# A change to a kernel

A Trainium2 kernel in raw Bass for eight cores. Each change is traced through the code before it is run; then its result is given, and at the end why.

## The inputs

From the reference program:

~~~python
kernel_name = 'mk_seq_preln_d2_jaxref_r8_445b5a'
~~~

The reference program's inputs, by name, type and shape, before any split over the cores:

~~~text
L0_attn_x: float32 [2, 2048, 128]
L0_attn_w_qkv: float32 [128, 384]
L0_attn_w_proj: float32 [128, 128]
L0_attn_b_proj: float32 [128]
L0_ffn_w_gate: float32 [352, 128]
L0_ffn_w_up: float32 [352, 128]
L0_ffn_w_down: float32 [128, 352]
L1_attn_la_wqs: float32 [16, 128, 64]
L1_attn_la_wks: float32 [16, 128, 64]
L1_attn_la_wvs: float32 [16, 128, 64]
L1_attn_la_pw: float32 [1024, 128]
L1_attn_la_pb: float32 [128]
L1_attn_la_g: float32 [128]
L1_attn_la_b: float32 [128]
L1_attn_lf_w1: float32 [128, 512]
L1_attn_lf_b1: float32 [512]
L1_attn_lf_w2: float32 [512, 128]
L1_attn_lf_b2: float32 [128]
L1_attn_lf_g: float32 [128]
L1_attn_lf_b: float32 [128]
L1_attn_sa_wqs: float32 [16, 128, 64]
L1_attn_sa_wks: float32 [16, 128, 64]
L1_attn_sa_wvs: float32 [16, 128, 64]
L1_attn_sa_pw: float32 [1024, 128]
L1_attn_sa_pb: float32 [128]
L1_attn_sa_g: float32 [128]
L1_attn_sa_b: float32 [128]
L1_attn_pf_w1: float32 [128, 512]
L1_attn_pf_b1: float32 [512]
L1_attn_pf_w2: float32 [512, 128]
L1_attn_pf_b2: float32 [128]
L1_attn_pf_g: float32 [128]
L1_attn_pf_b: float32 [128]
L1_ffn_Wqkv: float32 [6, 128, 3072]
L1_ffn_q_scale: float32 [6, 64]
L1_ffn_k_scale: float32 [6, 64]
L1_ffn_Wo: float32 [6, 1024, 128]
L1_ffn_ln_g: float32 [6, 128]
L1_ffn_ln_b: float32 [6, 128]
L1_ffn_W1: float32 [6, 128, 682]
L1_ffn_b1: float32 [6, 682]
L1_ffn_W2: float32 [6, 341, 128]
L1_ffn_b2: float32 [6, 128]
~~~

## The kernel

This version passes the check below. Parts that the changes do not touch are left out, as marked.

~~~python
from contextlib import ExitStack
import concourse.bass as bass
from concourse import mybir
from concourse.alu_op_type import AluOpType as ALU
import numpy as np
F32 = mybir.dt.float32
BF16 = mybir.dt.bfloat16
ACT = mybir.ActivationFunctionType
AX = mybir.AxisListType
P = 128
D = 128
BATCH, SEQ = 2, 2048
NCORES = 8
CPB = NCORES // BATCH
NT = SEQ // P
NTB = NT
CH = 4
NC = NT // CH
CW = CH * P
EPS = 1e-5
W32 = 32
NWIN = SEQ // W32
NTD = 6
EARLY = 2
LOOKBACK = 34
WPT = P // W32
# ... lines 27 to 29 left out
NPART = 3
PAIRS = ((0, 0), (0, 1), (1, 0), (1, 1), (0, 2), (2, 0))
HALF = 64
MROW = 32
HPG = 4
NG0 = H0 // HPG
QC = 512
H, HD = 16, 64
INNER = H * HD
HP = H // 2
# ... lines 40 to 47 left out
def upto(i, per=1, extra=0):
    return max((i + 1) * per + extra, 0)
# ... lines 50 to 54 left out
class Kit:
# ... lines 56 to 59 left out
    def sb(self, name, shape, dt=F32):
        return self.ctx.enter_context(self.nc.sbuf_tensor(self.tag + name, shape, dt))
    def ps(self, name, shape, dt=F32):
        return self.ctx.enter_context(self.nc.psum_tensor(self.tag + name, shape, dt))
    def sem(self, name):
        self.sems.append(self.nc.alloc_semaphore(name=self.tag + name))
        return self.sems[-1]
# ... lines 67 to 82 left out
        block = ctx.enter_context(nc.Block())
        @block.sync
        def _(sp):
            fetch(sp, stores, stored)
            fetch(sp, loads, loaded)
# ... lines 88 to 94 left out
        block = ctx.enter_context(nc.Block())
        @block.scalar
        def _(act):
            act.wait_ge(momented, 1)
            nc.scalar.activation(sd[:, :], mv[:, :, 1], ACT.Sqrt, bias=eps[:, 0:1]).then_inc(rooted, 1)
        @block.vector
        def _(dve):
            nc.vector.memset(eps[:, :], EPS)
            if add:
                nc.vector.tensor_tensor(out=X[:, 0:nt, :], in0=X[:, 0:nt, :], in1=Y[:, 0:nt, :], op=ALU.add)
                dve.drain()
            for t in range(nt):
                nc.vector.bn_stats(st[:, t, :], X[:, t, :])
            dve.drain()
            for t in range(nt):
                nc.vector.bn_aggr(mv[:, t, :], st[:, t, :])
            dve.drain().then_inc(momented, 1)
            dve.wait_ge(rooted, 1)
            nc.vector.reciprocal(rs[:, :], sd[:, :])
            dve.drain()
            for t in range(nt):
                nc.vector.tensor_scalar(Y[:, t, :], X[:, t, :], mv[:, t, 0:1], rs[:, t:t + 1], ALU.subtract, ALU.mult)
# ... lines 117 to 119 left out
        def _(dve):
            nc.vector.tensor_tensor(out=X[:, 1:NTD, :], in0=X[:, 1:NTD, :], in1=Y[:, 1:NTD, :], op=ALU.add)
def store_pass(nc, X, out, stored):
    with nc.Block() as block:
        @block.sync
        def _(sp):
            sp.dma_start(out.rearrange("(t p) f -> p t f", p=P), X[:, 1:NTD, :]).then_inc(stored, 16)
            sp.wait_ge(stored, 16)
def window_pass(nc, R, w, const, prefetch):
    W = W32
    with ExitStack() as ctx:
        k = Kit(nc, ctx, "C_a_")
        xs = k.sb("xs", [P, 2, P])
        qT = k.sb("qT", [P, HP, P])
# ... lines 134 to 141 stand in the diff
        pS = k.ps("pS", [P, 2, 512])
        pO = k.ps("pO", [P, 2, 512])
# ... lines 144 to 150 stand in the diff
        @block.sync
        def _(sp):
            fetch(sp, prefetch, fetched)
        x_bank, y_bank = pS[:, 1, HP * W:HP * W + P], pS[:, 0, HP * W:HP * W + D]
        S4 = pS[:, :, 0:HP * W].rearrange("p r (h w) -> p r h w", w=W)
        @block.tensor
        def _(pe):
            def x_transpose(t):
                pe.wait_ge(x_s, upto(t - 1))
                pe.wait_ge(shifted, upto(min(t - 3, NT - 1)))
                nc.tensor.transpose(x_bank, R[:, t, :], const["ident"][:, :]).then_inc(x_T, 1)
            def features(t, c):
                if c == 0:
                    pe.wait_ge(x_s, upto(t))
                pe.wait_ge(t_sb, upto(t, 4, c - 5))
                for i in range(4):
                    col = (c * 4 + i) * P
                    last = nc.tensor.matmul(pt[:, c % 2, i * P:(i + 1) * P], w["wqk"][:, col:col + P], xs[:, t % 2, :],
                                            start=True, stop=True)
                last.then_inc(t_ps, 1)
            def scores(t, r):
                if r == 0:
                    pe.wait_ge(t_sb, upto(t, 4))
                    pe.wait_ge(shifted, upto(t - 1))
                    pe.wait_ge(x_s, upto(min(t + 2, NT - 1)))
                    pe.wait_ge(y_sb, upto(t - 2))
                for i in range(HP):
                    for q in range(WPT):
                        lo = W * q
                        last = nc.tensor.matmul(pS[lo:lo + W, r, i * W:(i + 1) * W], qT[64 * r:64 * r + 64, i, lo:lo + W],
                                                kT[64 * r:64 * r + 64, i, lo:lo + W], start=True, stop=True,
                                                skip_group_check=True)
# ... lines 183 to 196 stand in the diff
                for c in range(2):
                    pe.wait_ge(v_sb, upto(t - 1, 2, c - 1))
                    nc.tensor.matmul(pv[:, c, :], xs[:, t % 2, :], w["wv"][:, c * 512:(c + 1) * 512],
                                     start=True, stop=True).then_inc(v_ps, 1)
            def project(t):
                pe.wait_ge(o_sb, upto(t))
                pe.wait_ge(y_sb, upto(t - 1))
                pe.wait_ge(shifted, upto(min(t + 1, NT - 1)))
                for i in range(HP):
                    last = nc.tensor.matmul(y_bank, oT[:, i, :], w["wo"][:, i, :], start=(i == 0), stop=(i == HP - 1))
                last.then_inc(y_ps, 1)
            x_transpose(0)
            for t in range(NT + 3):
                now, one, two, three = (has(t - i, NT) for i in range(4))
                for c in range(4):
                    if one:
                        features(t - 1, c)
                    if c == 1 and three:
                        project(t - 3)
                if has(t + 1, NT):
# ... lines 217 to 219 left out
                if one:
                    scores(t - 1, 0)
                    scores(t - 1, 1)
                if two:
                    attend(t - 2)
        @block.scalar
        def _(act):
            for t in range(NT + 2):
                now, one, two = has(t, NT), has(t - 1, NT), has(t - 2, NT)
                if one:
                    for c in range(4):
                        act.wait_ge(t_ps, upto(t - 1, 4, c - 3))
                        if c == 0:
# ... lines 233 to 246 stand in the diff
                        act.wait_ge(v_ps, upto(t, 2, c - 1))
                        nc.scalar.copy(v[:, t % 4, c * 512:(c + 1) * 512], pv[:, c, :]).then_inc(v_sb, 1)
                if one:
                    act.wait_ge(shifted, upto(t - 1))
                    act.wait_ge(scaled, upto(t - 2))
                    nc.scalar.activation(pr[:, :], z[:, :], ACT.Exp, scale=1.0 / 8.0).then_inc(exped, 1)
                if two:
                    act.wait_ge(o_ps, upto(t - 2))
# ... lines 255 to 263 stand in the diff
                dve.wait_ge(x_T, upto(t))
                dve.wait_ge(v_ps, upto(t - 2, 2))
                dve.wait_ge(t_ps, upto(t - 2, 4))
                nc.vector.tensor_copy(xs[:, t % 2, :], x_bank).then_inc(x_s, 1)
            x_copy(0)
            for t in range(NT + 3):
                one, three = has(t - 1, NT), has(t - 3, NT)
                if three:
                    dve.wait_ge(y_ps, upto(t - 3))
                    nc.vector.tensor_tensor(out=R[:, t - 3, :], in0=R[:, t - 3, :], in1=y_bank, op=ALU.add).then_inc(y_sb, 1)
                if has(t + 1, NT):
                    x_copy(t + 1)
                if one:
                    dve.wait_ge(scored, upto(t - 1))
# ... lines 278 to 280 left out
                    for r in range(2):
                        last = nc.vector.tensor_tensor(
                            out=z[:, r * HP * W:(r + 1) * HP * W].rearrange("p (h w) -> p h w", w=W),
                            in0=S4[:, r], in1=bcast(mx[:, r * HP:(r + 1) * HP], W), op=ALU.subtract)
                    last.then_inc(shifted, 1)
                    nc.vector.tensor_tensor(out=R[:, t - 1, :], in0=R[:, t - 1, :], in1=w["pb"][:, :], op=ALU.add)
                    dve.wait_ge(exped, upto(t - 1))
                    flat = [a[:, :].rearrange("p (h w) -> p h w", w=W) for a in (pr, pn)]
                    nc.vector.tensor_reduce(sm[:, :], flat[0], AX.X, ALU.add)
                    dve.drain()
                    nc.vector.reciprocal(rs[:, :], sm[:, :])
                    dve.drain()
                    nc.vector.tensor_tensor(out=flat[1], in0=flat[0], in1=bcast(rs[:, :], W), op=ALU.mult).then_inc(scaled, 1)
                    dve.drain()
# ... lines 295 to 302 stand in the diff
    dve.drain()
    for i in range(n):
        last = nc.vector.bn_aggr(mv[:, i, :], st[:, i, :])
    return last
def normalise(nc, dve, out, src, mv, sd, rs, n=CH):
    nc.vector.reciprocal(rs[:, 0:n], sd[:, 0:n])
    dve.drain()
    for i in range(n):
        last = nc.vector.tensor_scalar(out[:, i, :], src[:, i, :], mv[:, i, 0:1], rs[:, i:i + 1],
                                       ALU.subtract, ALU.mult)
    return last
def relu_pass(nc, tag, R, w, const, prefetch=(), n_chunks=NC, ch=CH, plain=None):
    AHEAD = min(3, n_chunks)
    NJ = F1 // P
    with ExitStack() as ctx:
# ... lines 318 to 328 left out
        pa = k.ps("pa", [P, CW])
        ph = k.ps("ph", [P, NJ, CW])
        py = k.ps("py", [P, CW])
# ... lines 332 to 338 left out
        block = ctx.enter_context(nc.Block())
        @block.sync
        def _(sp):
            fetch(sp, prefetch, fetched)
            if plain is not None:
                for c in range(n_chunks):
                    tiles = slice(c * ch, (c + 1) * ch)
                    sp.wait_ge(finished, upto(c))
                    sp.dma_start(plain[:, tiles, :], R[:, tiles, :]).then_inc(stored, 16)
                sp.wait_ge(stored, 16 * n_chunks)
# ... lines 349 to 353 left out
        def _(pe):
            def step(c, p):
                one = has(c - 1, n_chunks)
                if one:
                    pe.wait_ge(x_T, upto(c - 1))
                    for j in range(NJ):
                        pe.wait_ge(h_sb, upto(c - 2, NJ, j - NJ + 1))
                        nc.tensor.matmul(ph[:, j, 0:ch * P], w["w1"][:, j * P:(j + 1) * P], x1T[:, 1 - p, :],
                                         start=True, stop=True).then_inc(h_ps, 1)
                if has(c, n_chunks):
                    pe.wait_ge(x1_sb, upto(c))
                    pe.wait_ge(x_T, upto(c - 1))
                    for i in range(ch):
                        last = nc.tensor.transpose(pa[:, i * P:(i + 1) * P], x1[:, c % (AHEAD + 1), i, :], const["ident"][:, :])
                    last.then_inc(x_ps, 1)
                if one:
                    pe.wait_ge(h_sb, upto(c - 1, NJ))
                    pe.wait_ge(y_in, upto(c - 2))
                    for i in range(ch):
                        for j in range(NJ):
                            last = nc.tensor.matmul(py[:, i * P:(i + 1) * P], hT[:, j, i * P:(i + 1) * P],
                                                    w["w2"][:, j, :], start=(j == 0), stop=(j == NJ - 1))
                    last.then_inc(y_ps, 1)
            lagged(n_chunks, 2, 1, step)
        @block.scalar
        def _(act):
            def first_root(c):
                act.wait_ge(momented, upto(c))
                nc.scalar.activation(sd[:, 0, :], mv[:, 0, :, 1], ACT.Sqrt, bias=const["eps"][:, 0:1]).then_inc(rooted, 1)
            for c in range(AHEAD):
                first_root(c)
            def step(c, p):
                if has(c - 1, n_chunks):
                    act.wait_ge(y_ps, upto(c - 2))
                    for j in range(NJ):
                        act.wait_ge(h_ps, upto(c - 1, NJ, j - NJ + 1))
                        nc.scalar.activation(hT[:, j, :], ph[:, j, 0:ch * P], ACT.Relu, bias=w["b1"][:, j:j + 1]).then_inc(h_sb, 1)
                if has(c - 2, n_chunks):
                    act.wait_ge(momented2, upto(c - 2))
                    nc.scalar.activation(sd[:, 1, :], mv[:, 1, :, 1], ACT.Sqrt, bias=const["eps"][:, 0:1]).then_inc(rooted2, 1)
                if has(c + 1, n_chunks) and c + 1 >= AHEAD:
                    first_root(c + 1)
                if has(c, n_chunks):
                    act.wait_ge(x_ps, upto(c))
                    act.wait_ge(h_ps, upto(c - 2, NJ))
                    nc.scalar.copy(x1T[:, p, :], pa[:, 0:ch * P]).then_inc(x_T, 1)
            lagged(n_chunks, 2, 2, step)
# ... lines 401 to 427 left out
        def _(pool):
            def first_gain(c):
                pool.wait_ge(n_sb, upto(c))
                pool.wait_ge(y_in, upto(c - AHEAD - 1))
                x = x1[:, c % (AHEAD + 1), :, :]
                nc.gpsimd.tensor_tensor(out=x, in0=xn[:, :, :], in1=wide(w["g1"][:, :]), op=ALU.mult).then_inc(gained, 1)
                pool.drain()
                nc.gpsimd.tensor_tensor(out=x, in0=x, in1=wide(w["o1"][:, :]), op=ALU.add).then_inc(x1_sb, 1)
            def second_gain(c):
                pool.wait_ge(n2_sb, upto(c))
                r4 = R[:, c * ch:(c + 1) * ch, :]
                nc.gpsimd.tensor_tensor(out=r4, in0=yn[:, :, :], in1=wide(w["g2"][:, :]), op=ALU.mult).then_inc(gained2, 1)
                pool.drain()
                nc.gpsimd.tensor_tensor(out=r4, in0=r4, in1=wide(w["o2"][:, :]), op=ALU.add).then_inc(finished, 1)
                pool.drain()
            for c in range(AHEAD):
                first_gain(c)
            for c in range(n_chunks):
                second_gain(c)
                if c + AHEAD < n_chunks:
                    first_gain(c + AHEAD)
def split_qkv_pass(nc, R, x, Vc, scratch, stacks, w, const, moves, fp4):
    with ExitStack() as ctx:
# ... lines 451 to 457 left out
        pa = k.ps("pa", [P, CW])
        pqk = k.ps("pqk", [P, 2, 2, CW])
        pv = k.ps("pv", [P, CW])
# ... lines 461 to 464 left out
        v_ps, v_sb, ones, eps_set = k.sem("v_ps"), k.sem("v_sb"), k.sem("ones"), k.sem("eps_set")
# ... lines 466 to 471 left out
        def first_stacks(half, r):
            cols = slice(half * SEQ // 2, (half + 1) * SEQ // 2)
            q = of_parity(scratch["q"][:, 0:HPG * HD0, cols], r)
            k2 = scratch["k"][0:HPG, :, cols].rearrange("(jj r) (a d) t -> r a d jj t", r=2, d=HD0)[r]
            lo, late = HALF * r, HALF * r + MROW + NPART
            places = [("q", q, (0, 0, 1, 1), (0, 2)), ("k", k2, (0, 1, 0, 1), (2, 0))]
            moves = []
            for name, parts_of, low, high in places:
                rows = [lo + HD0 * i for i in range(4)] + [late, late + HD0]
                moves += [(stacks[name][at:at + HD0, 0, :, cols], parts_of[part]) for at, part in zip(rows, low + high)]
# ... lines 482 to 484 left out
        block = ctx.enter_context(nc.Block())
        @block.tensor
        def _(pe):
            def normed_features(c):
                pe.wait_ge(n_sb, upto(c))
                pe.wait_ge(n_T, upto(c - 1))
                for i in range(CH):
                    last = nc.tensor.transpose(pa[:, i * P:(i + 1) * P], xn[:, i, :], const["ident"][:, :])
                last.then_inc(n_ps, 1)
            pe.wait_ge(ident_in, 16)
            normed_features(0)
            pe.wait_ge(qkv_in, 16)
            for c in range(NC):
                pe.wait_ge(n_T, upto(c))
                pe.wait_ge(split, upto(c - 2))
                for i in range(2):
                    last = nc.tensor.matmul(pqk[:, c % 2, i, :], w["qkv"][:, i * D:(i + 1) * D], xnT[:, c % 2, :],
                                            start=True, stop=True)
                last.then_inc(qk_ps, 1)
                if c + 1 < NC:
                    normed_features(c + 1)
                pe.wait_ge(v_sb, upto(c - 1))
                for i in range(CH):
                    last = nc.tensor.matmul(pv[:, i * P:(i + 1) * P], xnT[:, c % 2, i * P:(i + 1) * P],
                                            w["qkv"][:, 2 * D:3 * D], start=True, stop=True)
                last.then_inc(v_ps, 1)
        @block.scalar
        def _(act):
            def first(c):
# ... lines 514 to 516 left out
                act.wait_ge(v_ps, upto(c - 2))
                nc.scalar.copy(xnT[:, c % 2, :], pa[:, :]).then_inc(n_T, 1)
            act.wait_ge(eps_set, 1)
            first(0)
            for c in range(NC):
                act.wait_ge(qk_ps, upto(c))
                act.wait_ge(written[c % 2], upto(c // 2 - 1, NW))
                nc.scalar.copy(parts[:, c % 2, :, 0, :], pqk[:, c % 2, :, :]).then_inc(high, 1)
# ... lines 525 to 527 left out
                act.wait_ge(v_ps, upto(c))
                for i in range(CH):
                    dst = Vc[:, :, c * CH + i, :, 0:HD0]
                    last = nc.scalar.copy(dst, pv[:, i * P:(i + 1) * P].rearrange("p (g j d) -> p g j d", g=NG0, j=HPG))
                last.then_inc(v_sb, 1)
# ... lines 533 to 545 left out
        def _(dve):
            nc.vector.memset(const["eps"][:, :], EPS).then_inc(eps_set, 1)
            nc.vector.memset(Vc[:, :, :, :, :], 1.0).then_inc(ones, 1)
            def norm(c):
                src = R[:, c * CH:(c + 1) * CH, :]
                dve.wait_ge(x_in[c], 16)
                moments(nc, dve, st, mv, src).then_inc(momented, 1)
                dve.wait_ge(rooted, upto(c))
                dve.wait_ge(n_ps, upto(c - 1))
                normalise(nc, dve, xn, src, mv, sd, rs).then_inc(n_sb, 1)
                dve.drain()
            norm(0)
            for c in range(NC):
                if c + 1 < NC:
                    norm(c + 1)
                p = c % 2
                dve.wait_ge(high, upto(c))
                nc.vector.tensor_tensor(out=rest[:, :, :], in0=pqk[:, p, :, :], in1=parts[:, p, :, 0, :], op=ALU.subtract)
                dve.drain()
                nc.vector.tensor_copy(parts[:, p, :, 1, :], rest[:, :, :])
                dve.drain()
                nc.vector.tensor_tensor(out=parts[:, p, :, 2, :], in0=rest[:, :, :], in1=parts[:, p, :, 1, :],
                                        op=ALU.subtract).then_inc(split, 1)
                dve.drain()
        @block.gpsimd
        def _(pool):
            nc.gpsimd.memset(fp4.ws[:, :, :], 0.0).then_inc(fp4_zeroed, 1)
            pool.drain()
            nc.gpsimd.memset(stacks["v"][:, :, :, :, :], 0.0)
            two_ones = float(np.array([0xBF80BF80], np.uint32).view(np.float32)[0])
            nc.gpsimd.memset(stacks["none"][:, :].bitcast(F32), 0.0)
            for lo in (MROW, HALF + MROW):
                pool.drain()
                nc.gpsimd.memset(stacks["q"][lo:lo + NPART].bitcast(F32), 0.0)
                pool.drain()
                nc.gpsimd.memset(stacks["k"][lo:lo + NPART].bitcast(F32), two_ones)
        @block.sync
        def _(sp):
            def load(c):
                tiles = slice(c * CH, (c + 1) * CH)
# ... lines 586 to 597 left out
            for c in range(NC):
                sp.wait_ge(split, upto(c))
                cols = slice(c * CW, (c + 1) * CW)
# ... lines 601 to 617 left out
def full_attention_pass(nc, Vc, AO, scratch, stacks, const, fp4):
# ... lines 619 to 624 left out
    with ExitStack() as ctx:
# ... lines 626 to 632 left out
        pM = k.ps("pM", [P, 3, 512])
        pS = k.ps("pS", [P, 4, 512])
        pO = k.ps("pO", [P, 512])
# ... lines 636 to 640 left out
        o_sb, o_tp, o_out = k.sem("o_sb"), k.sem("o_tp"), k.sem("o_out")
        block = ctx.enter_context(nc.Block())
# ... lines 643 to 671 left out
        last = []
# ... lines 673 to 676 left out
        def pair(hp):
            return slice(2 * hp, 2 * hp + 2)
        def bank(use):
            return pM[:, index[use] % 3, :]
        def stack(j):
            lo = HALF * (j % 2)
            return slice(lo, lo + K)
        def max_rows(j):
            lo = HALF * (j % 2) + MROW
            return slice(lo, lo + NPART)
        def load(eng, gi, heads):
            par = gi % 2
            for j in heads:
                h, lo, jj = gi * HPG + j, HALF * (j % 2), j // 2
                late = lo + MROW + NPART
# ... lines 692 to 694 left out
                moves = [(qst[lo:lo + 16, par, jj, :], q[0:1].broadcast_to([2, HD0, SEQ])),
                         (qst[lo + 16:lo + 32, par, jj, :], q[1:2].broadcast_to([2, HD0, SEQ])),
                         (qst[late:late + HD0, par, jj, :], q[0]),
                         (qst[late + HD0:late + 2 * HD0, par, jj, :], q[2]),
                         (kst[lo:lo + 32, par, jj, :], k[:, 0:2 * HD0, :].broadcast_to([2, 2 * HD0, SEQ])),
# ... lines 700 to 710 left out
        def _(sp):
            load(sp, 1, range(HPG))
            for gi in range(2, NGRP):
                sp.wait_ge(o_out, (gi - 1) * NQ)
                load(sp, gi, range(HPG))
# ... lines 716 to 744 left out
        def _(pe):
# ... lines 746 to 755 left out
            def max_unit(use):
# ... lines 757 to 761 left out
                rows = stack(j)
                nc.tensor.matmul(bank(use), qst[rows, gi % 2, j // 2, q0:q0 + P],
                                 kst[rows, gi % 2, j // 2, kb * 512:(kb + 1) * 512], start=True, stop=True).then_inc(max_ps, 1)
# ... lines 765 to 772 left out
            def turn_output(use):
                n = use[1]
                pe.wait_ge(o_sb, n + 1)
# ... lines 776 to 782 left out
            def scores(n, kt, hp):
# ... lines 784 to 788 left out
                for r in range(2):
                    rows = stack(r)
                    last = nc.tensor.matmul(pS[:, 2 * hp + r, :], kst[rows, par, hp, kt * P:(kt + 1) * P],
                                            qst[rows, par, hp, q0:q0 + QC], start=True, stop=True)
# ... lines 793 to 796 left out
            def times_v(n, kt, hp):
                if kt == 0 and hp == 0:
                    pe.wait_ge(v_in, n // NQ + 1)
                    pe.wait_ge(o_sb, n)
                pe.wait_ge(e_sb, (n * KT + kt) * 2 + (hp + 1))
                for j in (2 * hp, 2 * hp + 1):
                    last = nc.tensor.matmul(pO[32 * j:32 * j + 32, :], vst[:, n // NQ % 2, kt, j, :], pe_[:, kt % 2, j, :],
# ... lines 804 to 826 left out
        def _(act):
            def rows(slot):
                for i in slot:
                    if stream[i][0] == "row":
# ... lines 831 to 833 left out
                        for r in range(2):
                            last = nc.scalar.copy(qst[max_rows(r), n // NQ % 2, :, q0:q0 + P],
                                                  bank(stream[i])[max_rows(r), 0:HPG // 2 * P].rearrange("p (j q) -> p j q", q=P))
                        last.then_inc(m_row, 1)
            def output(n):
                act.wait_ge(pv_done, (n + 1) * KT)
                act.wait_ge(o_tp, n)
                nc.scalar.copy(oS[:, :], pO[:, :]).then_inc(o_sb, 1)
            rows(first)
            for n in range(STEPS):
                for kt in range(KT):
                    rows(opening.get((n, kt), []))
# ... lines 846 to 883 left out
def head_output_pass(nc, AO, R, w, const):
    NQ, NQT = SEQ // QC, QC // P
    with ExitStack() as ctx:
        k = Kit(nc, ctx, "ho_")
        at = k.sb("at", [P, 2, CH, D])
        aT = k.sb("aT", [P, 2, CW])
        pa, py = k.ps("pa", [P, 2, CW]), k.ps("py", [P, 2, CW])
        a_in, a_ps, a_T, y_ps, y_in = (k.sem(n) for n in ("a_in", "a_ps", "a_T", "y_ps", "y_in"))
        block = ctx.enter_context(nc.Block())
        @block.tensor
        def _(pe):
            def features(c):
                pe.wait_ge(a_in, upto(c))
                pe.wait_ge(a_T, upto(c - 2))
                for i in range(CH):
                    last = nc.tensor.transpose(pa[:, c % 2, i * P:(i + 1) * P], at[:, c % 2, i, :], const["ident"][:, :])
                last.then_inc(a_ps, 1)
            features(0)
            for c in range(NC):
                if c + 1 < NC:
                    features(c + 1)
                pe.wait_ge(a_T, upto(c))
                pe.wait_ge(y_in, upto(c - 2))
                for i in range(CH):
                    last = nc.tensor.matmul(py[:, c % 2, i * P:(i + 1) * P], aT[:, c % 2, i * P:(i + 1) * P], w["proj"][:, :],
                                            start=True, stop=True)
                last.then_inc(y_ps, 1)
        @block.scalar
        def _(act):
            def gather(c):
                act.wait_ge(a_ps, upto(c - 2))
                for g in range(NG0):
                    src = AO[:, g * NQ + c, :, :].rearrange("p (t j) d -> p t (j d)", j=HPG)
                    last = nc.scalar.copy(at[:, c % 2, :, 32 * g:32 * g + 32], src)
                last.then_inc(a_in, 1)
            gather(0)
            for c in range(NC):
                if c + 1 < NC:
                    gather(c + 1)
                act.wait_ge(a_ps, upto(c))
                act.wait_ge(y_ps, upto(c - 2))
                nc.scalar.copy(aT[:, c % 2, :], pa[:, c % 2, :]).then_inc(a_T, 1)
        @block.vector
        def _(dve):
            bias = w["bias"][:, :].unsqueeze(1).broadcast_to([P, NT, D])
            nc.vector.tensor_tensor(out=R[:, :, :], in0=R[:, :, :], in1=bias, op=ALU.add)
            dve.drain()
            for c in range(NC):
                r4 = R[:, c * CH:(c + 1) * CH, :]
                dve.wait_ge(y_ps, upto(c))
                nc.vector.tensor_tensor(out=r4, in0=r4, in1=py[:, c % 2, :].rearrange("p (a n) -> p a n", n=D),
                                        op=ALU.add).then_inc(y_in, 1)
# ... lines 936 to 975 left out
def fp4_pass(nc, R, fp4, const, prefetch=()):
    NBX, NBH = D // FB, F0 // FB
    FCH, ws = F_CHUNKS, fp4.ws
    with ExitStack() as ctx:
# ... lines 980 to 997 left out
        pa = k.ps("pa", [P, CW])
        pg, pu = k.ps("pg", [P, 2, 512]), k.ps("pu", [P, 2, 512])
        pt = k.ps("pt", [P, 2, 512])
        py = k.ps("py", [P, CW])
# ... lines 1002 to 1013 left out
        block = ctx.enter_context(nc.Block())
        @block.sync
        def _(sp):
            fetch(sp, prefetch, fetched)
        def blocks(ap):
            return ap.rearrange("p a (n b) -> p (a n) b", b=FB)
        def part(o, m, rows):
            return ws[0:rows, o:o + m // FB, :].rearrange("p a b -> p (a b)")
# ... lines 1022 to 1026 left out
        def _(pe):
# ... lines 1028 to 1060 left out
            for n, (m, of) in enumerate(weight_parts):
                if n >= 2:
                    pe.wait_ge(w_sb, n - 1)
                rows = of.shape[0]
                nc.tensor.transpose(pt[0:m, n % 2, 0:rows], of, const["ident"][0:rows, 0:rows]).then_inc(w_ps, 1)
# ... lines 1066 to 1083 left out
        def _(act):
# ... lines 1085 to 1093 left out
            def hidden_T(c):
                for i in range(CH):
# ... lines 1096 to 1098 left out
                    nc.scalar.copy(hqT[:, i % 2, 0:2, :], pt[:, i % 2, 0:2 * P].rearrange("p (j n) -> p j n", n=P))
                    nc.scalar.copy(hqT[0:FCH[2], i % 2, 2, :], pt[0:FCH[2], i % 2, 2 * P:3 * P]).then_inc(t_sb, 1)
            root(0)
            for c in range(NC + 2):
# ... lines 1103 to 1114 left out
                if c == 0:
                    for n, to in enumerate(weights_T):
                        act.wait_ge(w_ps, n + 1)
                        nc.scalar.copy(to, pt[0:to.shape[0], n % 2, 0:to.shape[1]]).then_inc(w_sb, 1)
# ... lines 1119 to 1129 left out
                if now:
                    act.wait_ge(x_ps, upto(c))
                    nc.scalar.copy(xqT[:, c % 2, :], pa[:, :]).then_inc(x_T, 1)
        @block.gpsimd
        def _(pool):
            def step(c, p):
                for sign, hv, out, t, d, nb in ((signs_x, halved_x, signed_x, sgx, c, CH * NBX),
                                                (signs_h, halved_h, signed_h, sg, c - 1, CH * NBH)):
                    if has(d, NC):
                        pool.wait_ge(sign, upto(d))
                        pool.wait_ge(hv, upto(d))
                        nc.gpsimd.tensor_tensor(out=t[:, :, :], in0=t[:, :, :], in1=bcast(buf["hs"][:, 0:nb], FB),
                                                op=ALU.mult).then_inc(out, 1)
            lagged(NC, 2, 2, step)
# ... lines 1144 to 1193 left out
def row(a, n=P):
    return a.unsqueeze(0).broadcast_to([P, n])
def global_attention_stage(nc, X, fp4, a, scratch, const):
    with ExitStack() as ctx:
        k = Kit(nc, ctx, "A_")
        w = {"qkv": k.sb("qkv", [P, 3 * D]), "proj": k.sb("proj", [P, D]), "bias": k.sb("bias", [P, D])}
        AO = k.sb("AO", [P, NT, H0, HD0])
# ... lines 1201 to 1209 left out
class WindowWeights:
    def __init__(self, k, a):
        self.a = a
        self.w = {"wqk": k.sb("wqk", [P, 2 * INNER]), "wv": k.sb("wv", [P, INNER]), "wo": k.sb("wo", [P, HP, D]),
# ... lines 1214 to 1217 left out
    def attention(self, pre, own):
        w, a, A = self.w, self.a, "L1_attn_" + pre
        def per_head(ap):
            return ap.rearrange("p (h k) -> p h k", k=HD)
        return [(per_head(w["wqk"][:, 0:INNER]), a[A + "_wqs"].rearrange("h d k -> d h k")),
                (per_head(w["wqk"][:, INNER:]), a[A + "_wks"].rearrange("h d k -> d h k")),
                (per_head(w["wv"][:, :]), a[A + "_wvs"].rearrange("h d k -> d h k")),
# ... lines 1225 to 1234 left out
def across_pass(nc, E, Q, w, const, prefetch):
    NS, G = NT // 2, 4
    W = NWIN
    with ExitStack() as ctx:
        k = Kit(nc, ctx, "C_b_")
        xs = k.sb("xs", [P, 2, 3, P])
        qT = k.sb("qT", [P, HP, P])
        kT = k.sb("kT", [P, 2, HP, P])
        v = k.sb("v", [P, 2, 2, INNER])
        z, pr, pn = k.sb("z", [P, H * W]), k.sb("pr", [P, H * W]), k.sb("pn", [P, H * W])
        pT = k.sb("pT", [P, H, 2, W32])
        band = k.sb("band", [P, 2, H, 64])
        oT = k.sb("oT", [P, HP, P])
        mx, sm, rs = k.sb("mx", [P, H]), k.sb("sm", [P, H]), k.sb("rs", [P, H])
        pj = k.ps("pj", [P, 2, 512])
        pt = k.ps("pt", [P, 2, 512])
        pS = k.ps("pS", [P, 2, 512])
        pO = k.ps("pO", [P, 2, 512])
        x_T, x_s, t_ps, t_sb = k.sem("x_T"), k.sem("x_s"), k.sem("t_ps"), k.sem("t_sb")
        scored, shifted, exped, scaled, p_T = (k.sem(n) for n in ("scored", "shifted", "exped", "scaled", "p_T"))
        banded, v_ps, v_sb, zeroed = k.sem("banded"), k.sem("v_ps"), k.sem("v_sb"), k.sem("zeroed")
        o_ps, o_sb, y_ps, y_sb = k.sem("o_ps"), k.sem("o_sb"), k.sem("y_ps"), k.sem("y_sb")
        fetched = k.sem("fetched")
        block = ctx.enter_context(nc.Block())
        NF = 6
        @block.sync
        def _(sp):
            fetch(sp, prefetch, fetched)
        def heads(ap):
            return ap.rearrange("p (h w) -> p h w", w=W)
        S3 = pS[:, :, :].rearrange("p r (h w) -> p (r h) w", w=W)
        C_BANK, X_BANK, Y_BANK = [0, 1, 1, 0, 1, 0], 1, 0
        @block.tensor
        def _(pe):
# ... lines 1269 to 1273 left out
            def features(s, c):
# ... lines 1275 to 1282 left out
                for i in range(4):
                    col = (0 if c < 2 else INNER) + (c % 2 * 4 + i) * P
                    last = nc.tensor.matmul(pt[:, C_BANK[c], i * P:(i + 1) * P], w["wqk"][:, col:col + P],
                                            xs[:, s % 2, c // 2, :], start=True, stop=True)
                last.then_inc(t_ps, 1)
            def scores(s, r):
# ... lines 1289 to 1291 left out
                for i in range(HP):
                    for g in range(G):
                        last = nc.tensor.matmul(
                            pS[W32 * g:W32 * g + W32, r, i * W:(i + 1) * W], qT[64 * r:64 * r + 64, i, W32 * g:W32 * g + W32],
                            kT[64 * r:64 * r + 64, g // 2, i, W * (g % 2):W * (g % 2) + W], start=True, stop=True,
                            skip_group_check=True)
                if r == 1:
                    last.then_inc(scored, 1)
            def values(s, chunks):
                for n in chunks:
                    pe.wait_ge(v_sb, upto(s, 4, n - 2 - 3))
                    nc.tensor.matmul(pj[:, n % 2, :], xs[:, s % 2, 1 + n // 2, :], w["wv"][:, n % 2 * 512:n % 2 * 512 + 512],
                                     start=True, stop=True).then_inc(v_ps, 1)
            def attend(s):
                pe.wait_ge(banded, upto(s))
                pe.wait_ge(v_sb, upto(s, 4))
                pe.wait_ge(o_sb, upto(s - 1))
                for i in range(HP):
                    for tt in range(2):
                        for r in range(2):
                            col = (2 * i + r) * HD
                            at = i % 4 * P + 64 * tt
                            last = nc.tensor.matmul(pO[64 * r:64 * r + 64, i // 4, at:at + 64], v[:, s % 2, tt, col:col + HD],
                                                    band[:, tt, r * HP + i, :], start=True, stop=True)
                last.then_inc(o_ps, 1)
            def project(s):
                pe.wait_ge(o_sb, upto(s))
# ... lines 1319 to 1323 left out
                for i in range(HP):
                    last = nc.tensor.matmul(pt[:, Y_BANK, 0:D], oT[:, i, :], w["wo"][:, i, :],
                                            start=(i == 0), stop=(i == HP - 1))
                last.then_inc(y_ps, 1)
            x_transposes(0)
            for s in range(NS + 2):
                now, one, two = (has(s - i, NS) for i in range(3))
                for c in range(NF):
                    if now:
                        features(s, c)
                    if c == 1 and two:
# ... lines 1335 to 1345 left out
        def _(act):
            def make_band(s, half):
                if half == 0:
                    act.wait_ge(zeroed, 1)
                    act.wait_ge(p_T, upto(s))
                    act.wait_ge(o_ps, upto(s - 1))
                for g in (2 * half, 2 * half + 1):
                    j = g % 2
                    for kb in range(2):
                        rows = 64 * j + W32 * kb
                        last = nc.scalar.copy(band[rows:rows + W32, g // 2, :, W32 * j:W32 * j + W32],
                                              pT[W32 * g:W32 * g + W32, :, kb, :])
                if half == 1:
                    last.then_inc(banded, 1)
            for s in range(NS + 1):
                if s < NS:
                    for c in range(NF):
# ... lines 1363 to 1366 left out
                        nc.scalar.copy(dst, pt[:, C_BANK[c], :].rearrange("p (a n) -> p a n", n=P)).then_inc(t_sb, 1)
                for half in range(2):
                    if s >= 1:
                        make_band(s - 1, half)
                    if s < NS:
                        for n in (2 * half, 2 * half + 1):
                            act.wait_ge(v_ps, upto(s, 4, n - 3))
                            if n == 0:
                                act.wait_ge(o_ps, upto(s - 2))
                            nc.scalar.copy(v[:, s % 2, n // 2, n % 2 * 512:n % 2 * 512 + 512], pj[:, n % 2, :]).then_inc(v_sb, 1)
# ... lines 1377 to 1380 left out
                if s >= 1:
                    act.wait_ge(o_ps, upto(s - 1))
                    act.wait_ge(y_ps, upto(s - 2))
                    nc.scalar.copy(oT[:, :, :].rearrange("p h q -> p (h q)"),
                                   pO[:, :, :].rearrange("p a b -> p (a b)")).then_inc(o_sb, 1)
        @block.gpsimd
        def _(pool):
            nc.gpsimd.memset(band[:, :, :, :], 0.0).then_inc(zeroed, 1)
        @block.vector
        def _(dve):
            def x_copies(s):
                dve.wait_ge(x_T, upto(s))
                dve.wait_ge(v_ps, upto(s - 2, 4))
                nc.vector.tensor_copy(xs[:, s % 2, :, :].rearrange("p a n -> p (a n)"), pt[:, X_BANK, 0:3 * P]).then_inc(x_s, 1)
            x_copies(0)
            for s in range(NS + 1):
                if s + 1 < NS:
                    x_copies(s + 1)
                if s < NS:
# ... lines 1400 to 1403 left out
                    nc.vector.tensor_tensor(out=heads(z[:, :]), in0=S3, in1=bcast(mx[:, :], W),
# ... lines 1405 to 1411 left out
                    nc.vector.tensor_tensor(out=heads(pn[:, :]), in0=heads(pr[:, :]), in1=bcast(rs[:, :], W),
                                            op=ALU.mult).then_inc(scaled, 1)
                    dve.drain()
                    nc.vector.tensor_tensor(out=heads(pn[:, :]), in0=heads(pn[:, :]),
                                            in1=w["own"][:, 0:W].unsqueeze(1).broadcast_to([P, H, W]), op=ALU.subtract)
# ... lines 1417 to 1421 left out
                if s < NS:
                    dve.wait_ge(banded, upto(s - 1))
                    nc.vector.transpose(pT[:, :, :, :].rearrange("p h a b -> p (h a b)"), pn[:, :]).then_inc(p_T, 1)
def window_stage(nc, E, weights, scratch, const, prefetch):
    plain = scratch.rearrange("(t p) f -> p t f", p=P)
    places = scratch.rearrange("(m t j) f -> j m t f", m=NWIN, t=NT, j=2)
    quads = scratch.rearrange("(m s g) f -> g m s f", m=NWIN, s=NT // 2, g=4)
    with ExitStack() as ctx:
        Q = Kit(nc, ctx, "C_").sb("Q", [P, NT // 2, D])
        queries = [(Q[W32 * g:W32 * g + W32, :, :], quads[g, 0:W32]) for g in range(4)]
        window_pass(nc, E, weights.w, const, prefetch=weights.feed("la", "lf") + prefetch)
        relu_pass(nc, "C_f_", E, weights.f, const, prefetch=weights.attention("sa", 64), n_chunks=NT // 2, ch=2, plain=plain)
# ... lines 1434 to 1438 left out
class RotaryWeights:
    def __init__(self, nc, k, a):
        self.a = a
        self.wqk, self.wv, self.wo = k.sb("wqk", [P, 2 * INNER]), k.sb("wv", [P, INNER]), k.sb("wo", [P, HP, D])
        self.qk_scale = k.sb("qk_scale", [P, 4 * HD])
# ... lines 1444 to 1448 left out
            def _(dve):
                nc.vector.memset(self.w2[64:P, NJ2 - 1, :], 0.0)
    def projections(self, l):
        wqkv = self.a["L1_ffn_Wqkv"][l]
        return [(self.wqk[:, :], wqkv[:, 0:2 * INNER]), (self.wv[:, :], wqkv[:, 2 * INNER:])] + [
                (self.qk_scale[:, HD * i:HD * i + HD],
                 self.a["L1_ffn_q_scale" if i < 2 else "L1_ffn_k_scale"][l:l + 1].broadcast_to([P, HD])) for i in range(4)]
# ... lines 1456 to 1469 left out
def rotary_tables(k):
    return {"mask": k.sb("mask", [P, NTD, 64], BF16), "kfac": k.sb("kfac", [P, 1]), "inner": k.sb("inner", [P, NTD]),
            "rot": k.sb("rot", [P, NTD, 4 * HD]), "shift": k.sb("shift", [P, 3, P])}
# ... lines 1473 to 1476 left out
def rotary_stage(nc, R, sets, tab, const):
# ... lines 1478 to 1483 left out
    W, SCALE = 2 * W32, 8.0
    with ExitStack() as ctx:
        k = Kit(nc, ctx, "D_")
        xs = k.sb("xs", [P, 2, P])
        carry = k.sb("carry", [P, 2])
        qT = k.sb("qT", [P, HP, P])
        kT = k.sb("kT", [P, 2, HP, W32 + P])
        v = k.sb("v", [P, 4, INNER])
        z = k.sb("z", [P, H * W])
        pr = k.sb("pr", [P, H * W])
        pn = k.sb("pn", [P, H * W])
        pT = k.sb("pT", [P, H, 2, W32])
        band = k.sb("band", [P, H, P])
        edge = k.sb("edge", [P, H, W32])
        oT = k.sb("oT", [P, HP, P])
        mx, sm, rs = k.sb("mx", [P, H]), k.sb("sm", [P, H]), k.sb("rs", [P, H])
# ... lines 1500 to 1511 left out
        pO = k.ps("pO", [P, 2, 512])
# ... lines 1513 to 1516 left out
        shifted, exped, scaled, p_T = k.sem("shifted"), k.sem("exped"), k.sem("scaled"), k.sem("p_T")
        banded, pool_banded, v_ps, v_sb = k.sem("banded"), k.sem("pool_banded"), k.sem("v_ps"), k.sem("v_sb")
        o_ps, o_sb, y_ps, y_sb = k.sem("o_ps"), k.sem("o_sb"), k.sem("y_ps"), k.sem("y_sb")
# ... lines 1520 to 1522 left out
        zeroed = k.sem("zeroed")
        w_in = [[k.sem(f"{part}_in{i}") for i in range(2)] for part in ("projections", "output", "feed")]
        block = ctx.enter_context(nc.Block())
# ... lines 1526 to 1559 left out
        def _(sp):
            for l in range(1, DEPTH):
                for part, moves in enumerate(loads(l)):
                    if l >= 2:
                        done = last_of[l - 2]
                        if part == 0:
                            sp.wait_ge(projected, upto(done, 4))
                            sp.wait_ge(rot_ready, upto(done))
                        elif part == 1:
                            sp.wait_ge(y_ps, upto(done))
                        else:
                            sp.wait_ge(f_ps, upto(done))
                    for to, src in moves:
                        sp.dma_start(to, src).then_inc(w_in[part][l % 2], 16)
        @block.tensor
        def _(pe):
# ... lines 1576 to 1597 left out
            def scores(t, r):
# ... lines 1599 to 1607 left out
                for i in range(HP):
                    for q in range(WPT):
                        lo = W32 * q
# ... lines 1611 to 1615 left out
            def attend(t):
                if t == 0:
                    pe.wait_ge(zeroed, 1)
                pe.wait_ge(banded, upto(t))
                pe.wait_ge(pool_banded, upto(t))
                pe.wait_ge(v_sb, upto(min(t + 2, n_items - 1), 2))
# ... lines 1622 to 1629 left out
                last.then_inc(o_ps, 1)
            def v_chunks(t):
                pe.wait_ge(o_sb, upto(t - 3))
                if t < 3:
                    pe.wait_ge(v_sb, upto(t - 1, 2))
                for c in range(2):
                    nc.tensor.matmul(pO[:, c, :], xs[:, t % 2, :], here[t].wv[:, c * 512:(c + 1) * 512],
                                     start=True, stop=True).then_inc(v_ps, 1)
            def project(t):
                wait_weights(pe, 1, t)
                pe.wait_ge(o_sb, upto(t))
# ... lines 1641 to 1679 left out
            for t in range(n_items + 4):
                now, one, two, three, four = (has(t - i, n_items) for i in range(5))
# ... lines 1682 to 1714 left out
        def _(act):
# ... lines 1716 to 1720 left out
            def features(t, c):
# ... lines 1722 to 1726 left out
                nc.scalar.copy(dst, src).then_inc(t_sb, 1)
            def v_copies(t):
                for c in range(2):
                    act.wait_ge(v_ps, upto(t, 2, c - 1))
                    nc.scalar.copy(v[:, t % 4, c * 512:(c + 1) * 512], pO[:, c, :]).then_inc(v_sb, 1)
            def make_band(t):
                if t == 0:
                    act.wait_ge(zeroed, 1)
                act.wait_ge(p_T, upto(t))
                act.wait_ge(o_ps, upto(t - 1))
                for q, own in [(q, True) for q in range(POOL_BANDS, WPT)] + [(q, False) for q in range(WPT)]:
                    last = nc.scalar.copy(*band_copy(q, own))
                last.then_inc(banded, 1)
# ... lines 1740 to 1754 left out
            for t in range(n_items + 4):
                now, one, two, three, four = (has(t - i, n_items) for i in range(5))
# ... lines 1757 to 1780 left out
                if two:
                    act.wait_ge(o_ps, upto(t - 2))
                    act.wait_ge(y_ps, upto(t - 3))
                    nc.scalar.copy(oT[:, :, :].rearrange("p h q -> p (h q)"),
                                   pO[:, :, :].rearrange("p a b -> p (a b)")).then_inc(o_sb, 1)
# ... lines 1786 to 1795 left out
        def _(dve):
# ... lines 1797 to 1801 left out
            def x_shift(t):
                p, i, x = t % 2, tile[t], bank("x", t)
                dve.wait_ge(x_T, upto(t))
                dve.wait_ge(v_ps, upto(t - 2, 2))
# ... lines 1806 to 1835 left out
            for t in range(-1, n_items + 4):
                now, one, two, three, four = (has(t - i, n_items) for i in range(5))
# ... lines 1838 to 1884 left out
                if one:
                    dve.drain()
                    dve.wait_ge(banded, upto(t - 2))
                    dve.wait_ge(pool_banded, upto(t - 2))
                    nc.vector.transpose(pT[:, :, :, :].rearrange("p h a b -> p (h a b)"), pn[:, :]).then_inc(p_T, 1)
# ... lines 1890 to 1895 left out
        def _(pool):
# ... lines 1897 to 1909 left out
            def make_band(t):
                pool.wait_ge(p_T, upto(t))
                pool.wait_ge(o_ps, upto(t - 1))
# ... lines 1913 to 1921 left out
            last.then_inc(zeroed, 1)
            pool.drain()
            for t in range(n_items + 2):
# ... lines 1925 to 1936 left out
                for c in range(4):
                    nc.gpsimd.tensor_tensor(
                        out=qn[:, c, :].rearrange("p (h d) -> p h d", d=HD),
                        in0=qc[:, c, :].rearrange("p (h d) -> p h d", d=HD),
                        in1=bcast(rn[:, 8 * c:8 * c + 8], HD), op=ALU.mult).then_inc(normed, 1)
# ... lines 1942 to 2011 left out
def kernel(**inputs):
# ... lines 2013 to 2018 left out
    for core in range(NCORES):
# ... lines 2020 to 2028 left out
    for core in range(NCORES):
# ... lines 2030 to 2032 left out
        rows = min((NTD - 1) * P, SEQ - start)
        y[b, start + skip:start + rows] = result.results[core]["out"][skip:rows]
    return y
~~~

## The check

Each version is built for the chip and then run in the instruction-level simulator with its race detector on. The run must end, and the outputs must be finite and agree with the reference within bounds. A version can fail by a data race, a semaphore race, a deadlock, NaN or inf, wrong values, a read of memory that it has not written, or a refusal by the build. The simulator fills memory that was never written with NaN and refuses most reads of bytes that still belong to an earlier tile. The race detector takes semaphore waits and drains, with what follows from them, as order. Queue order serves between TensorE's matmuls and transposes, except in the row-tile case below; on another engine it does not order a compute instruction's write after an earlier compute instruction's read, whatever the distance. It also counts as data races, when nothing orders them, two engines on one PSUM bank and 32-partition quadrant, reads included; two matmuls from different row tiles of one tiling mode into one bank and quadrant; and two Pool instructions in which different Q7 cores both read or both write the same 16 partitions, the cores being counted from each operand's start partition. A wait on an engine's compute instruction covers its earlier compute instructions. Most reads of SBUF or PSUM bytes last written under another tensor's name are refused, padding included.

## Change 1, to the kernel above

~~~diff
--- before.py
+++ after.py
@@ -134,8 +134,7 @@
         kT = k.sb("kT", [P, HP, P])
         v = k.sb("v", [P, 4, INNER])
         z, pr, pn = k.sb("z", [P, H * W]), k.sb("pr", [P, H * W]), k.sb("pn", [P, H * W])
-        pT = k.sb("pT", [P, H, W])
-        band = k.sb("band", [P, H, P])
+        pT = k.sb("pT", [P, 2, H, W])
         oT = k.sb("oT", [P, HP, P])
         mx, sm, rs = k.sb("mx", [P, H]), k.sb("sm", [P, H]), k.sb("rs", [P, H])
         pt = k.ps("pt", [P, 2, 512])
@@ -144,7 +143,7 @@
         pv = k.ps("pv", [P, 2, 512])
         x_T, x_s, t_ps, t_sb = k.sem("x_T"), k.sem("x_s"), k.sem("t_ps"), k.sem("t_sb")
         scored, shifted, exped, scaled, p_T = (k.sem(n) for n in ("scored", "shifted", "exped", "scaled", "p_T"))
-        banded, v_ps, v_sb, zeroed = k.sem("banded"), k.sem("v_ps"), k.sem("v_sb"), k.sem("zeroed")
+        v_ps, v_sb = k.sem("v_ps"), k.sem("v_sb")
         o_ps, o_sb, y_ps, y_sb = k.sem("o_ps"), k.sem("o_sb"), k.sem("y_ps"), k.sem("y_sb")
         fetched = k.sem("fetched")
         block = ctx.enter_context(nc.Block())
@@ -183,14 +182,17 @@
                 if r == 1:
                     last.then_inc(scored, 1)
             def attend(t):
-                pe.wait_ge(banded, upto(t))
+                pe.wait_ge(p_T, upto(t))
                 pe.wait_ge(v_sb, upto(t, 2))
                 pe.wait_ge(o_sb, upto(t - 1))
                 for i in range(HP):
                     for r in range(2):
                         col = (2 * i + r) * HD
-                        last = nc.tensor.matmul(pO[64 * r:64 * r + 64, i // 4, (i % 4) * P:(i % 4 + 1) * P],
-                                                v[:, t % 4, col:col + HD], band[:, r * HP + i, :], start=True, stop=True)
+                        for q in range(WPT):
+                            rows, at = slice(W * q, W * q + W), (i % 4) * P + W * q
+                            last = nc.tensor.matmul(pO[64 * r:64 * r + 64, i // 4, at:at + W], v[rows, t % 4, col:col + HD],
+                                                    pT[rows, t % 2, r * HP + i, :], start=True, stop=True,
+                                                    skip_group_check=True)
                 last.then_inc(o_ps, 1)
             def values(t):
                 pe.wait_ge(x_s, upto(t))
@@ -233,14 +235,6 @@
                             act.wait_ge(scored, upto(t - 2))
                         dst = (qT if c < 2 else kT)[:, 4 * (c % 2):4 * (c % 2) + 4, :]
                         nc.scalar.copy(dst, pt[:, c % 2, :].rearrange("p (a n) -> p a n", n=P)).then_inc(t_sb, 1)
-                if two:
-                    act.wait_ge(zeroed, 1)
-                    act.wait_ge(p_T, upto(t - 2))
-                    act.wait_ge(o_ps, upto(t - 3))
-                    for q in range(WPT):
-                        lo = W * q
-                        last = nc.scalar.copy(band[lo:lo + W, :, lo:lo + W], pT[lo:lo + W, :, :])
-                    last.then_inc(banded, 1)
                 if now:
                     act.wait_ge(o_ps, upto(t - 4))
                     for c in range(2):
@@ -255,9 +249,6 @@
                     act.wait_ge(y_ps, upto(t - 3))
                     nc.scalar.copy(oT[:, :, :].rearrange("p h q -> p (h q)"),
                                    pO[:, :, :].rearrange("p a b -> p (a b)")).then_inc(o_sb, 1)
-        @block.gpsimd
-        def _(pool):
-            nc.gpsimd.memset(band[:, :, :], 0.0).then_inc(zeroed, 1)
         @block.vector
         def _(dve):
             def x_copy(t):
@@ -295,8 +286,8 @@
                     nc.vector.tensor_tensor(out=flat[1], in0=flat[1], in1=w["own"][:, 0:W].unsqueeze(1).broadcast_to([P, H, W]),
                                             op=ALU.subtract)
                     dve.drain()
-                    dve.wait_ge(banded, upto(t - 2))
-                    nc.vector.transpose(pT[:, :, :].rearrange("p h a -> p (h a)"), pn[:, :]).then_inc(p_T, 1)
+                    dve.wait_ge(o_ps, upto(t - 3))
+                    nc.vector.transpose(pT[:, (t - 1) % 2].rearrange("p h a -> p (h a)"), pn[:, :]).then_inc(p_T, 1)
 def moments(nc, dve, st, mv, src, n=CH):
     for i in range(n):
         nc.vector.bn_stats(st[:, i, :], src[:, i, :])
~~~

### Trace

1. The hunks, in order.
   - Allocation: `pT` goes from `[P, H, W]` to `[P, 2, H, W]`, and `band` is gone.
   - Semaphores: `banded` and `zeroed` are gone.
   - `attend`: it waits on `p_T` where it waited on `banded`. Each K=128 matmul becomes four K=32 matmuls over `q`, writing 32-column pieces of `pO` and reading `v[rows, ...]` and `pT[rows, t % 2, ...]`.
   - ScalarE: the band copies and their waits on `zeroed`, `p_T` and `o_ps` are gone.
   - GpSimd: the block with the memset of `band` is gone.
   - VectorE: the transpose waits on `o_ps, upto(t - 3)` where it waited on `banded`, and writes `pT[:, (t - 1) % 2]`.

2. Space. `band` held 16·128·4 = 8192 bytes per partition. `pT` grows from 16·32·4 = 2048 to 4096 bytes. SBUF use falls by 6144 bytes and PSUM is unchanged, so nothing overflows.

3. Names. Does anything printed still use `banded`, `zeroed` or `band` in `window_pass`? The PE, ACT and Pool uses go with the hunks, and the DVE wait is replaced. The other stages own their semaphores under their own kits. No stale name shows.

4. Arithmetic of the new product. The DVE transpose works in 32×32 blocks, so partition 32q+j of `pT` at (h, a) holds `pn` of partition 32q+a at (h, j). That is key j of window q against query a. With `v[rows]` stationary (K=32 keys, M=64) and `pT[rows, t % 2, head, :]` moving (N=32 queries), the output is 64 head features by 32 queries at column `(i % 4) * P + 32q`.
   - For i=3, q=3, the columns are 480 to 511 of bank `i // 4` = 0. For i=7 they are the same columns of bank 1.
   - The old block-diagonal `band` gave the same numbers, since its other blocks were zero. Head `r * HP + i` and `col = (2 * i + r) * HD` are paired as before. The values agree.

5. Are the bytes of `pT` written before they are read? For `attend(0)`, `pe.wait_ge(p_T, 1)` needs the transpose of trip 1, which writes slot `(1 - 1) % 2` = 0 over all 512 columns and 128 partitions. `attend(0)` reads slot 0. `attend(1)` needs `p_T` 2 and reads slot 1. `attend(15)` needs 16 and reads slot 1, written at t=16. The removed memset is not missed, since no zero padding is read.

6. Can the transpose overwrite a slot that is still being read? At trip t the writer fills slot (t−1)%2, last read by `attend(t-3)`. The wait is `o_ps >= upto(t - 3)` = t−2.
   - t=1 and t=2: the bound is 0, for slots 0 and 1, both fresh.
   - t=3: `o_ps >= 1`, `attend(0)` done, slot 0 rewritten.
   - t=8: `o_ps >= 6`, `attend(5)` done, slot 1.
   - t=16: `o_ps >= 14`, `attend(13)` done, slot 1.

   `last.then_inc(o_ps, 1)` is on the last of 64 matmuls. The Trainium skill's TensorE page says matmuls start and complete in program order, so one increment covers them all. The slot reuse closes.

7. Can the new DVE wait form a cycle? `attend(t-3)` is issued by PE at its trip t−1. It needs `p_T` t−2 (DVE trip t−2), `v_sb` 2(t−2) and `o_sb` t−3. At t=3, `attend(0)` comes after `scores(1, *)`, which need `shifted` 1 from DVE trip 1, `t_sb` and `x_s`. `x_s` up to `x_copy(3)` for `scores(1)` comes from DVE trip 2, before the transpose of trip 3. None needs DVE to be past trip 3's transpose, so no cycle shows.

8. Waits removed from ScalarE. The band copies sat before the `v` copies and the `oT` copy.
   - The `v` copy into slot t%4 keeps `act.wait_ge(o_ps, upto(t - 4))`, and slot t%4 was last read by `attend(t-4)`.
   - The `exp` keeps `shifted` and `scaled`. The `oT` copy keeps `o_ps, upto(t - 2)` and `y_ps, upto(t - 3)`.
   - `attend` itself waits `v_sb, upto(t, 2)` before reading `v`, and `o_sb, upto(t - 1)` before overwriting `pO`.

   Each access that relied on the removed waits has its own.

9. Legality of the operands. `v[rows]` and `pT[rows]` share start partitions 0, 32, 64 and 96, and the outputs start at 0 or 64 with 64 partitions. The output is fp32, 32 columns, inside one bank. `start=True, stop=True` makes each a group of one. A later `first_mm` clears bits but not data, so neighbouring columns survive.

10. How do the four `q` matmuls share PSUM? For i=0, r=0:
    - q=0 uses `rows` 0–31, row tile 0, and writes `pO[0:64, 0, 0:32]`.
    - q=1 uses `rows` 32–63, row tile 32, and writes `pO[0:64, 0, 32:64]`.
    - q=2 uses row tile 64, with columns 64–95.
    - q=3 uses row tile 96, with columns 96–127.

    All four lie in bank 0 of `pO`, on quadrants 0 and 1. All are in the same 32-row by 64-column mode, and nothing stands between them. Is queue order enough? The Trainium skill's PSUM page says that different row tiles may not access one bank at the same time, that software must synchronise them, and that two such writes into one bank × quadrant raise a collision, even though the columns are disjoint. Start and completion order does not prevent the overlap, since different row groups run concurrently.

11. Does another line separate them? The waits of `attend` all stand before the `i` loop, and the only increment is after it. i=0 to 3 all hit bank 0 with all four row tiles, and i=4 to 7 do the same in bank 1. In `scores`, by contrast, the row tile is `64 * r` and the bank is `r`, so each row tile has its own bank. The new loop has no such separation.

12. Weighing. Slot reuse, startup, values, space and semaphore order hold on the printed lines. The pair q=0 and q=1 in the first `attend(0)` is a cross-row-tile write into one bank and quadrant, unordered on every schedule and repeated in all 16 tiles. No earlier failure shows: the first conflict arises at PE trip 2, and its columns are disjoint so the simulated values would be right. The forecast is a PSUM bank conflict reported as a data race.

Verdict before the run: it fails with a data race (chance of passing: 4 in 100).

### Result

The version failed with a data race.

~~~text
PsumBankConflict: PSUM bank conflict (core 0): PE WRITE(C_a_pO) and the earlier PE WRITE(C_a_pO) both use PSUM bank 4, partitions 0-31, and nothing orders them: the earlier instruction is PE instruction #3788 and engine PE is only synchronized with PE instructions through #3721. PSUM collision: two Tensor Engine matmuls from different row tiles (stationary operands at SBUF partitions 0 and 32, tiling mode 32x64) write the same PSUM bank quadrant (partitions 0-63 and 0-63) without ordering. The PE array runs different row tiles of one tiling mode concurrently; on trn2 this is NRT error 1004 (PSUM_COLLISION) at 4 or more fp32 columns per matmul and silently wrong sums at 1-2 columns.
Prior Instruction I-12396 :  PE Matmult wait:S[C_a_o_sb]>=0 out=[dt.float32@C_a_pO_set:[[1024, 64], [1, 32]]] in=[dt.float32@C_a_pT_set:[[1024, 32], [1, 32]], dt.float32@C_a_v_set:[[4096, 32], [1, 64]]] start_tensor_calc=True stop_tensor_calc=True tile_size=(32, 64) tile_position=(0, 0) 
Current Instruction I-12397 :  PE Matmult out=[dt.float32@C_a_pO_set+32:[[1024, 64], [1, 32]]] in=[dt.float32@C_a_pT_set+32768:[[1024, 32], [1, 32]], dt.float32@C_a_v_set+131072:[[4096, 32], [1, 64]]] start_tensor_calc=True stop_tensor_calc=True tile_size=(32, 64) tile_position=(32, 0) 
~~~

## Trying a fix

Steps 10 and 11 found this fault. Instructions I-12396 and I-12397 are `q` = 0 and 1 of `attend(0)`: row tiles 0 and 32, both in bank 4, the first of `C_a_pO`. A repair must order each row tile's matmuls after the previous tile's completion.

~~~diff
--- before.py
+++ after.py
@@ -144,5 +144,5 @@
         x_T, x_s, t_ps, t_sb = k.sem("x_T"), k.sem("x_s"), k.sem("t_ps"), k.sem("t_sb")
         scored, shifted, exped, scaled, p_T = (k.sem(n) for n in ("scored", "shifted", "exped", "scaled", "p_T"))
-        v_ps, v_sb = k.sem("v_ps"), k.sem("v_sb")
+        v_ps, v_sb, o_row = k.sem("v_ps"), k.sem("v_sb"), k.sem("o_row")
         o_ps, o_sb, y_ps, y_sb = k.sem("o_ps"), k.sem("o_sb"), k.sem("y_ps"), k.sem("y_sb")
         fetched = k.sem("fetched")
@@ -186,9 +186,12 @@
                 pe.wait_ge(v_sb, upto(t, 2))
                 pe.wait_ge(o_sb, upto(t - 1))
-                for i in range(HP):
-                    for r in range(2):
-                        col = (2 * i + r) * HD
-                        for q in range(WPT):
-                            rows, at = slice(W * q, W * q + W), (i % 4) * P + W * q
+                for q in range(WPT):
+                    if q > 0:
+                        last.then_inc(o_row, 1)
+                        pe.wait_ge(o_row, upto(t - 1, WPT - 1, q))
+                    rows = slice(W * q, W * q + W)
+                    for i in range(HP):
+                        for r in range(2):
+                            col, at = (2 * i + r) * HD, (i % 4) * P + W * q
                             last = nc.tensor.matmul(pO[64 * r:64 * r + 64, i // 4, at:at + W], v[rows, t % 4, col:col + HD],
                                                     pT[rows, t % 2, r * HP + i, :], start=True, stop=True,
~~~

With `q` outermost, each group of 16 matmuls has one row tile. The wait for 3t+q on `o_row` puts it after the previous group, and `o_sb` separates tile t from the last group of t-1. The three increments per tile match the three waits, and `o_ps` stays on the final matmul. No operand, column or byte total changes; one semaphore is added where two went. The remaining risk is a hazard elsewhere that the first report hid. Chance of passing: 90 in 100.

The patched version passed the check.

The pass confirms that ordering the four row tiles clears the conflict, and that the `o_row` counts neither deadlock nor race; the patched version was not run on a chip. The patch cures the fault. Ordering was not the only possible repair, as the try's "must" suggests: row tiles that write different banks need no order between them, but `pt`, `pS`, `pO` and `pv` already fill the eight banks. The patch gives up the overlap of the row tiles, and it orders slightly more than needed: each wait covers both banks of `pO`, so bank 0 also waits for the previous group's matmuls in bank 1.

## Why change 1 failed

The rule that decides is in the skill's PSUM page: different row tiles of one tiling mode may not write one bank and quadrant unordered, even in disjoint columns. Before the change, each product was a single K=128 matmul over all partitions of `v` and `band`, so `attend` had one row tile and queue order served.

The fault is real on a chip: the page reports error 1004 measured at 4 or more fp32 columns per matmul, and each of these writes 32.

The trace in hindsight. The forecast was right. Step 10 decided it, and step 11 ruled out any wait in between. Recounted: 8·2·4 = 64 matmuls per tile; SBUF falls by 8192 − 2048 = 6144 bytes; `o_ps` bounds are 1, 6 and 14 at t = 3, 8 and 16.

The failing run stopped at `attend(0)` and could not settle the no-cycle finding of step 7, which leans partly on left-out calls of `x_transpose` and `values`, nor step 12's claim about values. The patched version keeps the slot waits and every operand and output column, and it ran to the end with values within bounds, which supports both.

To carry over. When matmuls of one tiling mode take their operands from different row tiles, for instance after a full-K matmul is split, check that no two row tiles write one PSUM bank and quadrant unless a wait or an explicit drain orders them; disjoint columns and TensorE queue order are not enough.
